# Deformable convolution with layer norms, then a top-2 mixture of experts

A Trainium2 kernel in raw Bass, and a series of changes to it. Each change is traced through the code, then its result is given.

The kernel works through 32 bands of image tiles: each band is sampled at learned offsets, projected, normalised and gated, and its rows are scattered into `routed` in DRAM, ordered by expert. A plan made on the DVE, with small PE matmuls in `bank[7]`, turns the expert counts of the first 28 bands and of the last 4 into 63 and 15 blocks of 128 rows, with padding rows written by the sync queue. For each block the sync queue loads a slot of `rows_in`, the DVE copies that expert's first-layer weights and both biases from `w_all` into one of six slots of `w_blk`, the PE and ACT run the two layers, `finish` on the DVE adds the last bias into `y`, and the Pool queue scatters `y` to `result`. The sync queue then reads `result` back in groups of four bands (the load of the eighth and last group is not printed), `combine` adds the weighted outputs to `x1`, and each group is stored. Semaphores counted per band, link, block or slot order all of this.

## The inputs

The reference program's inputs, by name, type and shape:

~~~text
x: float32 [4, 32, 32, 128]
L0_conv_w_offset: float32 [3, 3, 128, 27]
L0_conv_b_offset: float32 [27]
L0_conv_filt: float32 [128, 128, 3, 3]
L0_ffn_gate_w: float32 [128, 8]
L0_ffn_gate_b: float32 [8]
L0_ffn_W1: float32 [8, 128, 256]
L0_ffn_b1: float32 [8, 256]
L0_ffn_W2: float32 [8, 256, 128]
L0_ffn_b2: float32 [8, 128]
~~~

## The kernel

This version passes the check below. Parts that the changes do not touch are left out, as marked.

~~~python
from contextlib import ExitStack
import concourse.bass as bass
from concourse import mybir
F32 = mybir.dt.float32
BF16 = mybir.dt.bfloat16
I32 = mybir.dt.int32
U32 = mybir.dt.uint32
ALU = mybir.AluOpType
ACT = mybir.ActivationFunctionType
AX_X = mybir.AxisListType.X
P = 128
IMAGES, SIDE = 4, 32
C = 128
TAPS = 9
OFFS = 3 * TAPS
TILE = 4
TILES = SIDE // TILE
BANDS = IMAGES * SIDE // TILE
BPI = BANDS // IMAGES
REACH = 2
HALO = REACH + 1
WIN = TILE + 2 * HALO
Q = WIN * WIN
PADDED = SIDE + 2 * HALO
BORDER_ROWS = PADDED - 1
PITCH = SIDE + HALO
STRIP_ROWS = HALO + IMAGES * PITCH
WINDOW_PARTS = ((0, HALO, TILES - 1), (HALO, HALO + TILE, 0), (HALO + TILE, WIN, 1))
WINDOW_LOADS = len(WINDOW_PARTS)
ZERO_ROWS = 40
GAP_PARTS = 16
WHERE = 384
OUTSIDE = 1e4
HATS = 2 * WIN
PARTS = 3
GROUP = 32
SLOT = 2 * GROUP
PAIRS = (TAPS + 1) // 2
TT = TILE * TILE
UNITS = [512, 512, 128]
GROUPS = [3, 3, 2]
EXPERTS, HID = 8, 256
HALVES = HID // P
BLOCK = P
SPLIT = 28
PART_BANDS = (SPLIT, BANDS - SPLIT)
PART_REGION = P * BANDS
REGION_BITS = 13
REGION = 1 << REGION_BITS
IDLE = PART_REGION + P * PART_BANDS[1] + BLOCK
IDLE_ROW = (EXPERTS - 1) * REGION + IDLE
assert P * SPLIT + BLOCK <= PART_REGION and IDLE + BLOCK <= REGION
PART_BLOCKS = tuple((2 * P * n + EXPERTS * (BLOCK - 1)) // BLOCK for n in PART_BANDS)
FIRST_BLOCKS = PART_BLOCKS[0]
BLOCKS = sum(PART_BLOCKS)
ROW = C + 1
QUEUED = 4
W_B2 = HID + HALVES
W_KEPT = W_B2 + C
WROW = W_KEPT + HALVES * C
RING = 6
AHEAD = RING - 1
ROWS = 16
PAD_RUN = 8
GB = 4
BACKS = BANDS // GB
FIRST_BACKS = SPLIT // GB
assert SPLIT % GB == 0
PACK, PACK_BITS = 8, 3
WORDS = (FIRST_BLOCKS + PACK - 1) // PACK
SECOND_WORDS = (PART_BLOCKS[1] + PACK - 1) // PACK
AT_PLAN, AT_WORDS, AT_COUNT = P, 3 * P // 2, 2 * P
T_RANK, T_REGION, T_THRESH = 0, EXPERTS, 3 * EXPERTS
T_TRI = T_THRESH + SPLIT
T_INDEX = T_TRI + EXPERTS * EXPERTS
T_ROW = T_INDEX + 1
T_PACK = T_ROW + 2
T_COLS = T_PACK + WORDS
LN_C_EPS, LN_T_EPS = 1e-6, 1e-5
N_CONSTS = 9
N_EARLY = 4
N_CLEARED = 11
SLOW_LINKS = 55
# ... lines 84 to 136 left out
def program(nc, x_rows, x_tiles, w_offset, b_offset, filt, gate_w, gate_b, experts,
            rel, spread, fold, base, ident, before, table, dest, padding, out):
    with ExitStack() as ctx:
        def sb(name, shape, dt=F32):
            return ctx.enter_context(nc.sbuf_tensor(name, shape, dt))
        def sem(name):
            return ctx.enter_context(nc.semaphore(name))
        lines = nc.dram_tensor("lines", [STRIP_ROWS, SIDE, C], F32, kind="Internal").ap()
        xpad = nc.dram_tensor("xpad", [IMAGES, PADDED, PADDED, C], F32, kind="Internal").ap()
        routed = nc.dram_tensor("routed", [EXPERTS * REGION, ROW], F32, kind="Internal").ap()
        result = nc.dram_tensor("result", [2 * P * BANDS + BLOCK, C], F32, kind="Internal").ap()
# ... lines 148 to 192 left out
        S = sb("S", [Q, 2, TAPS * P])
# ... lines 194 to 211 left out
        cw = sb("cw", [P, 4, TAPS])
        corner = wide[:, :].rearrange("p (q k c) -> p q k c", q=4, k=TAPS)
        gsum = sb("gsum", [P, TAPS, C])
        lg = sb("lg", [P, 2, EXPERTS])
# ... lines 216 to 221 left out
        place = sb("place", [P, EXPERTS])
        placed = sb("placed", [P, 2, EXPERTS])
        slot_f = sb("slot_f", [P, 2])
        slot = sb("slot", [P, 2, 2], U32)
        payload = sb("payload", [P, QUEUED, 2, ROW])
        e_all = sb("e_all", [P, BANDS, EXPERTS])
        e_sum = sb("e_sum", [P, BANDS])
        share = sb("share", [P, 2, BANDS])
        count = sb("count", [P, EXPERTS])
        over_t = wide[:, BANDS * C:BANDS * C + EXPERTS * SPLIT].rearrange("p (e n) -> p e n", e=EXPERTS)
        nblk = sb("nblk", [P, EXPERTS])
        tri_t = sb("tri_t", [P, EXPERTS, EXPERTS])
        upto = sb("upto", [P, EXPERTS])
        step_to = sb("step_to", [P, EXPERTS])
        passed = sb("passed", [P, EXPERTS])
        past = sb("past", [P, EXPERTS - 1])
        blk_row = sb("blk_row", [P, 1])
        blk_at = sb("blk_at", [P, 1])
        blk_e = sb("blk_e", [P, 1])
        blk_i = sb("blk_i", [1, 2, WORDS * PACK], I32)
        words = sb("words", [1, 2, WORDS], I32)
        pad_row = sb("pad_row", [1, 2, EXPERTS], I32)
        w_blk = sb("w_blk", [P, RING, W_KEPT])
        rows_in = sb("rows_in", [P, ROWS, ROW])
        rowsT = sb("rowsT", [C, RING, BLOCK])
        hid = sb("hid", [P, RING, HALVES, BLOCK])
        y = sb("y", [P, ROWS, C])
        y_first = wide[:, 0:4 * 2 * GB * C].rearrange("p (g c d) -> p g c d", g=4, c=2)
        y_more = sb("y_more", [P, BACKS - 4, 2, GB * C])
        bank = [ctx.enter_context(nc.psum_tensor(f"bank{n}", [P, 512], F32)) for n in range(8)]
        bank4b = bank[4][:, :].bitcast(BF16)
        S_ = {}
        for name in (
            "settled tables_ready zeroed border_written gap_written padded x_in_half x_in_0 x_in_1 x_in_2 x_in_3 x1_loaded "
            "experts_loaded early_loaded consts_loaded "
            "stats8 std8 rstd8 xn_ready xn_stored_first xn_stored_rest xnT_psum xnT_ready conv_psum conv_ready fold_psum "
            "offs_ready mask_ready near_ready near_psum far_ready dve_stat8 dve_hat dve_stat dve_rstd dve_slow "
            "pool_step dist_ready hat_ready hi_ready hat3_ready hatT_psum hatT_ready y_psum x_psum y_ready S_ready "
            "win_0 win_1 win_2 win_3 samp_psum samp_act e_psum x1_ready std1_ready mean1_ready xn2_ready "
            "t_psum xn2T_ready l_psum base_free base_loaded idx_ready gathered gsum_ready g_psum samp_slow "
            "route stashed place_psum place_ready placed_ready slot_f_ready slot_ready payload_ready scat_even scat_odd "
            "exp_in exp_out warmed share_step count_psum plan_step plan_psum plan_ready words_ready idle_written pads_written "
            "rows_in_0 rows_in_1 rows_in_2 rows_in_3 rows_in_4 rows_in_5 rows_in_6 rows_in_7 rows_in_8 rows_in_9 "
            "rows_in_10 rows_in_11 rows_in_12 rows_in_13 rows_in_14 rows_in_15 w_copied "
            "rowsT_psum rowsT_ready h_psum h_ready y_psum2 y_done "
            "sent_0 sent_1 sent_2 sent_3 sent_4 sent_5 sent_6 sent_7 sent_8 sent_9 sent_10 sent_11 sent_12 sent_13 sent_14 sent_15 "
            "back_0 back_1 back_2 back_3 back_4 back_5 back_6 back_7 scaled res_step out_ready stored"
        ).split():
            S_[name] = sem(name)
        s = type("Sems", (), S_)
        block = ctx.enter_context(nc.Block())
        HEAD, STRIDE = 4, 4
        STRIDES = min(BANDS - HEAD - 3, SPLIT + 2 - HEAD) // STRIDE
        TAIL = HEAD + STRIDE * STRIDES
        def band_loop(eng, step):
            for b in range(HEAD):
                step(b, b % 2, b // QUEUED + 1, b % QUEUED)
            with eng.Fori(0, STRIDES) as i:
                for place in range(STRIDE):
                    step(i * STRIDE + (HEAD + place), place % 2, i + 2, place)
            for b in range(TAIL, BANDS):
                step(b, b % 2, b // QUEUED + 1, b % QUEUED)
        def no_band(b):
            return isinstance(b, int) and not 0 <= b < BANDS
        def settle(eng):
            eng.sem_inc(s.settled, 1)
        rows_arrived = (s.rows_in_0, s.rows_in_1, s.rows_in_2, s.rows_in_3, s.rows_in_4, s.rows_in_5, s.rows_in_6,
                        s.rows_in_7, s.rows_in_8, s.rows_in_9, s.rows_in_10, s.rows_in_11, s.rows_in_12, s.rows_in_13,
                        s.rows_in_14, s.rows_in_15)
        sent = (s.sent_0, s.sent_1, s.sent_2, s.sent_3, s.sent_4, s.sent_5, s.sent_6, s.sent_7, s.sent_8, s.sent_9,
                s.sent_10, s.sent_11, s.sent_12, s.sent_13, s.sent_14, s.sent_15)
        back_arrived = (s.back_0, s.back_1, s.back_2, s.back_3, s.back_4, s.back_5, s.back_6, s.back_7)
        def y_back(g):
            return y_first[:, g] if g < 4 else y_more[:, g - 4]
        def all_sent(eng, blocks):
            for slot in range(ROWS):
                eng.wait_ge(sent[slot], 16 * len(range(slot, blocks, ROWS)))
        PLAN_LINKS = 12
        moe_bank = (bank[0], bank[1], bank[2], bank[3], bank[5], bank[6])
        def load_words(eng, kind, part, first, end):
            eng.wait_ge(s.experts_loaded, 16 * (EXPERTS // 2))
            eng.wait_ge(s.words_ready, part + 1)
            _, held = nc.values_load_multi_w_load_instructions(
                words[0:1, part, first:end], engines=[kind], min_val=0, max_val=(1 << PACK * PACK_BITS) - 1)
            return [(word >> PACK_BITS * at) & (EXPERTS - 1) for word in held for at in range(PACK)]
        x_arrived = (s.x_in_0, s.x_in_1, s.x_in_2, s.x_in_3)
        win_arrived = (s.win_0, s.win_1, s.win_2, s.win_3)
        def image_rows(m):
            return x_nat[:, m * BPI:(m + 1) * BPI, :]
        def rows_of(ap, n):
            return ap.rearrange("(one o) -> one o", one=1).broadcast_to([P, n])
        def part_of(b):
            return 1 if isinstance(b, int) and b >= SPLIT else 0
        def is_far(eng):
            eng.wait_ge(s.far_ready, 1)
            return eng.value_load(far[0:1, 0:1], min_val=0, max_val=1)
        def at_least(eng, semaphore, value):
            if not isinstance(value, int) or value > 0:
                eng.wait_ge(semaphore, value)
        @block.sync
        def _(sp):
            def load(dst, src):
                sp.dma_start(dst, src).then_inc(s.consts_loaded, 16)
# ... lines 325 to 375 left out
            def load_experts(e):
                sp.dma_start(w_all[:, e:e + 2, :], experts[:, e:e + 2, :]).then_inc(s.experts_loaded, 16)
            store_lines(0, 0, half, s.xn_stored_first)
            store_lines(0, half, half, s.xn_stored_first)
# ... lines 380 to 405 left out
            def write_paddings(part):
                sp.wait_ge(s.plan_step, part * PLAN_LINKS + 2)
                _, rows = nc.values_load_multi_w_load_instructions(
                    pad_row[0:1, part, :], engines=[mybir.EngineType.SP], min_val=0, max_val=IDLE_ROW)
                for row in rows:
                    sp.dma_start(routed[bass.ds(row, BLOCK), :].rearrange("(p j) w -> p j w", j=PAD_RUN),
                                 padding_sb[:, :, :].bitcast(F32)).then_inc(s.pads_written, 16)
            def first_rows(part, first):
                n = min(PACK, PART_BLOCKS[part] - first)
                _, rows = nc.values_load_multi_w_load_instructions(
                    blk_i[0:1, part, first:first + n], engines=[mybir.EngineType.SP], min_val=0, max_val=IDLE_ROW)
                return rows
            def load_rows(i, row):
                slot, uses = i % ROWS, i // ROWS
                at_least(sp, sent[slot], 16 * uses)
                sp.dma_start(rows_in[:, slot, :], routed[bass.ds(row, BLOCK), :]).then_inc(rows_arrived[slot], 16)
            def part_written(part):
                sp.wait_ge(s.scat_even, 32 * ((SPLIT if part == 0 else BANDS) // 2))
                sp.wait_ge(s.scat_odd, 32 * ((SPLIT if part == 0 else BANDS) // 2))
                sp.wait_ge(s.pads_written, 16 * EXPERTS * (part + 1))
            back = result[0:2 * P * BANDS, :].rearrange("(c p g b) d -> g p c (b d)", c=2, p=P, b=GB)
            def load_back(g):
                sp.dma_start(y_back(g), back[g]).then_inc(back_arrived[g], 16)
            write_paddings(0)
            sp.wait_ge(s.idle_written, 16)
            sp.wait_ge(s.plan_ready, 1)
            rows = first_rows(0, 0)
            part_written(0)
            for i in range(FIRST_BLOCKS):
                if i > 0 and i % PACK == 0:
                    rows = first_rows(0, i)
                load_rows(i, rows[i % PACK])
                if i == 26:
                    write_paddings(1)
            sp.wait_ge(s.plan_ready, 2)
            part_written(1)
            for j in range(PART_BLOCKS[1]):
                if j % PACK == 0:
                    rows = first_rows(1, j)
                load_rows(FIRST_BLOCKS + j, rows[j % PACK])
            all_sent(sp, FIRST_BLOCKS)
            for g in range(FIRST_BACKS):
                load_back(g)
            for g in range(BACKS):
                if g == FIRST_BACKS:
                    all_sent(sp, BLOCKS)
                sp.wait_ge(s.out_ready, g + 1)
                sp.dma_start(out[:, g * GB:(g + 1) * GB, :], x1[:, g * GB:(g + 1) * GB, :]).then_inc(s.stored, 16)
            sp.wait_ge(s.stored, 16 * BACKS)
        @block.gpsimd
        def _(pool):
# ... lines 457 to 465 left out
            nc.gpsimd.memset(seen[:, 0, :], 0.0).then_inc(s.zeroed, 1)
            nc.gpsimd.memset(seen2[:, SPLIT % 2, :], 0.0).then_inc(s.zeroed, 1)
            pool.wait_ge(s.early_loaded, 16 * N_EARLY)
            pool.wait_ge(s.consts_loaded, 16 * N_CONSTS)
            nc.gpsimd.tensor_copy(spread_sb[:, :], spread_f[:, :]).then_inc(s.tables_ready, 1)
            nc.gpsimd.tensor_copy(identb_sb[:, :], ident_sb[:, :]).then_inc(s.tables_ready, 1)
            nc.gpsimd.tensor_copy(before_sb[:, :], before_f[:, :]).then_inc(s.tables_ready, 1)
            def distances(b, par):
# ... lines 474 to 478 left out
            def split(b, par):
                hi, mid, lo = (hat3[:, par, 0:TAPS, :, part * WIN:(part + 1) * WIN] for part in range(PARTS))
                h = hat[:, par, :].rearrange("p (k yx j) -> p k yx j", k=TAPS, yx=2)
                r = rest[:, par, :].rearrange("p (k yx j) -> p k yx j", k=TAPS, yx=2)
                pool.wait_ge(s.hi_ready, b + 1)
                nc.gpsimd.tensor_tensor(r, h, hi, ALU.subtract).then_inc(s.pool_step, 1)
                nc.gpsimd.tensor_tensor(mid, h, hi, ALU.subtract).then_inc(s.pool_step, 1)
                pool.wait_ge(s.pool_step, b * 2 + 2)
                nc.gpsimd.tensor_tensor(lo, r, mid, ALU.subtract).then_inc(s.hat3_ready, 1)
            def stamp(b, q):
                nc.gpsimd.tensor_copy(payload[:, q, :, C:C + 1].bitcast(I32), dest_sb[:, b, :].unsqueeze(2)
                                      ).then_inc(s.payload_ready, 1)
# ... lines 491 to 499 left out
            def send(i):
                slot = i % ROWS
                pool.wait_ge(s.y_done, i + 1)
                nc.gpsimd.indirect_dma_start(
                    result, bass.IndirectOffsetOnAxis(rows_in[:, slot, C:C + 1].bitcast(U32), 0), y[:, slot, :],
                    None, bounds_check=2 * P * BANDS - 1, oob_is_err=False
                ).then_inc(sent[slot], 16)
            pool.wait_ge(s.offs_ready, 1)
            distances(0, 0)
# ... lines 509 to 537 left out
                def step(b, par, _, q):
                    known = isinstance(b, int)
                    if not known or b + 4 < BANDS:
                        distances(b + 4, par)
                    if not known or b >= 4:
                        scatter(b - 4, par, q)
                    if not known or b >= 2:
                        stamp(b - 2, (q + 2) % QUEUED)
                    if not known or b + 3 < BANDS:
                        split(b + 3, 1 - par)
# ... lines 548 to 558 left out
        def _(act):
            def load(dst, src, loaded):
                act.dma_start(dst, src).then_inc(loaded, 16)
# ... lines 562 to 628 left out
            def sample_view(par, g):
                t0 = sum(GROUPS[:g])
                return samp[:, par, :, :].rearrange("c k (t p) -> c t k p", t=TILES)[:, t0:t0 + GROUPS[g]]
# ... lines 632 to 650 left out
            def gelu(i):
# ... lines 652 to 654 left out
                for h in range(HALVES):
                    nc.scalar.activation(hid[:, slot, h, :], moe_bank[slot][:, (1 + h) * BLOCK:(2 + h) * BLOCK], ACT.Gelu,
                                         bias=w_blk[:, slot, HID + h:HID + h + 1]).then_inc(s.h_ready, 1)
            def gelu_table(n):
                act.wait_ge(s.warmed, n)
                nc.scalar.activation(warm[:, :], ones[:, :], ACT.Gelu).then_inc(s.warmed, 1)
# ... lines 661 to 687 left out
                def step(b, par, _, q):
                    known = isinstance(b, int)
                    if not known or 1 <= b:
                        copy_y(b, par, 1)
                    if not known or 1 <= b and b + 1 < BANDS:
                        evacuate_hatT(b + 1)
                    if not known or b >= 2:
                        evacuate_tokens(b - 2, par)
                    if not known or 1 <= b:
                        copy_y(b, par, 2)
                    if not known or 1 <= b and b + 2 < BANDS:
                        hi_part(b + 2, par)
                    if not known or b + 1 < BANDS:
                        copy_y(b + 1, 1 - par, 0)
                    evacuate_samples(b, par, 0)
                    if not known or b >= 1:
                        std_band(b - 1, 1 - par)
                    evacuate_samples(b, par, 1)
                    evacuate_samples(b, par, 2)
# ... lines 707 to 738 left out
        def _(dve):
# ... lines 740 to 827 left out
            CHAIN = 6
            DVE_KIND = mybir.EngineType.DVE
            def choose(b, par, link, part=None):
                if no_band(b):
                    return
                ranks = (seen, seen2)[part_of(b) if part is None else part]
                if link == 0:
                    dve.wait_ge(s.l_psum, b + 1)
                    nc.vector.tensor_tensor(lg[:, par, :], bank[4][:, 0:EXPERTS], gb_sb[:, :], ALU.add
                                            ).then_inc(s.route, 1)
                    return
                dve.wait_ge(s.route, b * CHAIN + link)
                if link == 1:
                    settle(dve)
                    nc.vector.max(top[:, par, :], lg[:, par, :]).then_inc(s.route, 1)
                elif link == 2:
                    settle(dve)
                    nc.vector.max_index(topi[:, par, :], top[:, par, :], lg[:, par, :]).then_inc(s.route, 1)
                    nc.vector.tensor_copy(top_all[:, b, :], top[:, par, :]).then_inc(s.stashed, 1)
                elif link == 3:
                    nc.vector.tensor_tensor(
                        chosen[:, par, :, :],
                        table_sb[:, T_RANK:T_RANK + EXPERTS].unsqueeze(1).broadcast_to([P, 2, EXPERTS]),
                        topi[:, par, 0:2].unsqueeze(2).broadcast_to([P, 2, EXPERTS]), ALU.is_equal
                    ).then_inc(s.route, 1)
                elif link == 4:
                    nc.vector.tensor_tensor(both[:, par, :], chosen[:, par, 0, :], chosen[:, par, 1, :], ALU.add
                                            ).then_inc(s.route, 1)
                else:
                    at_least(dve, s.place_psum, b)
                    nc.vector.tensor_tensor(ranks[:, 1 - par, :], ranks[:, par, :], both[:, par, :], ALU.add
                                            ).then_inc(s.route, 1)
            def place_rows(b, par, link, part=None):
                if no_band(b):
                    return
                region = T_REGION + EXPERTS * (part_of(b) if part is None else part)
                if link == 0:
                    dve.wait_ge(s.place_psum, b + 1)
                    nc.vector.tensor_tensor(place[:, :], bank[4][:, WHERE:WHERE + EXPERTS],
                                            table_sb[:, region:region + EXPERTS], ALU.add).then_inc(s.place_ready, 1)
                elif link == 1:
                    dve.wait_ge(s.place_ready, b + 1)
                    nc.vector.tensor_tensor(placed[:, :, :], chosen[:, par, :, :],
                                            place[:, :].unsqueeze(1).broadcast_to([P, 2, EXPERTS]), ALU.mult
                                            ).then_inc(s.placed_ready, 1)
                elif link == 2:
                    dve.wait_ge(s.placed_ready, b + 1)
                    at_least(dve, s.slot_ready, b)
                    nc.vector.tensor_reduce(slot_f[:, :], placed[:, :, :], AX_X, ALU.add).then_inc(s.slot_f_ready, 1)
                else:
                    dve.wait_ge(s.slot_f_ready, b + 1)
                    if not isinstance(b, int) or b >= 2:
                        dve.wait_ge((s.scat_even, s.scat_odd)[par],
                                    (b // 2) * 32 if isinstance(b, int) else (b - par) * 16)
                    nc.vector.tensor_copy(slot[:, par, :], slot_f[:, :]).then_inc(s.slot_ready, 1)
            def run(chain, b, par, links):
                for link in links:
                    chain(b, par, link)
            def plan(part, link):
                if link == 0:
                    dve.wait_ge(s.count_psum, part + 1)
                    nc.vector.tensor_copy(count[:, :], bank[7][:, AT_COUNT:AT_COUNT + EXPERTS]).then_inc(s.plan_step, 1)
                    return
                if link < PLAN_LINKS:
                    dve.wait_ge(s.plan_step, part * PLAN_LINKS + link)
                else:
                    dve.wait_ge(s.plan_psum, part + 1)
                n = PART_BANDS[part]
                region = T_REGION + EXPERTS * part
                if link == 1:
                    nc.vector.tensor_tensor(pad_row[:, part, :], count[0:1, :], table_sb[0:1, region:region + EXPERTS],
                                            ALU.add).then_inc(s.plan_step, 1)
                elif link == 2:
                    nc.vector.tensor_tensor(
                        over_t[:, :, 0:n], count[:, :].unsqueeze(2).broadcast_to([P, EXPERTS, n]),
                        table_sb[:, T_THRESH:T_THRESH + n].unsqueeze(1).broadcast_to([P, EXPERTS, n]), ALU.is_gt
                    ).then_inc(s.plan_step, 1)
                elif link == 3:
                    nc.vector.tensor_reduce(nblk[:, :], over_t[:, :, 0:n], AX_X, ALU.add).then_inc(s.plan_step, 1)
                elif link == 4:
                    nc.vector.tensor_tensor(
                        tri_t[:, :, :], nblk[:, :].unsqueeze(1).broadcast_to([P, EXPERTS, EXPERTS]),
                        table_sb[:, T_TRI:T_TRI + EXPERTS * EXPERTS].rearrange("p (a b) -> p a b", a=EXPERTS), ALU.mult
                    ).then_inc(s.plan_step, 1)
                elif link == 5:
                    nc.vector.tensor_reduce(upto[:, :], tri_t[:, :, :], AX_X, ALU.add).then_inc(s.plan_step, 1)
                elif link == 6:
                    nc.vector.tensor_scalar(step_to[:, :], nblk[:, :], -float(BLOCK), float(REGION), ALU.mult, ALU.add
                                            ).then_inc(s.plan_step, 1)
                elif link == 7:
                    nc.vector.scalar_tensor_tensor(passed[:, :], upto[:, :], table_sb[:, T_INDEX:T_INDEX + 1],
                                                   step_to[:, :], ALU.is_le, ALU.mult).then_inc(s.plan_step, 1)
                elif link == 8:
                    nc.vector.tensor_reduce(blk_row[:, :], passed[:, :], AX_X, ALU.add).then_inc(s.plan_step, 1)
                elif link == 9:
                    nc.vector.tensor_scalar(blk_at[:, :], blk_row[:, :], table_sb[:, T_ROW + part:T_ROW + part + 1],
                                            float(IDLE_ROW), ALU.add, ALU.min).then_inc(s.plan_step, 1)
                elif link == 10:
                    nc.vector.tensor_scalar(past[:, :], upto[:, 0:EXPERTS - 1], table_sb[:, T_INDEX:T_INDEX + 1], None,
                                            ALU.is_le).then_inc(s.plan_step, 1)
                elif link == 11:
                    nc.vector.tensor_reduce(blk_e[:, :], past[:, :], AX_X, ALU.add).then_inc(s.plan_step, 1)
                elif link == 12:
                    nc.vector.tensor_copy(blk_i[:, part, :], bank[7][0:1, AT_PLAN:AT_PLAN + WORDS * PACK]
                                          ).then_inc(s.plan_ready, 1)
                else:
                    nc.vector.tensor_copy(words[:, part, :], bank[7][0:1, AT_WORDS:AT_WORDS + WORDS]
                                          ).then_inc(s.words_ready, 1)
            def copy_weights(i, expert):
                slot = i % RING
                at_least(dve, s.y_done, i - (RING - 1))
                nc.vector.tensor_copy(w_blk[:, slot, :], w_all[:, expert, 0:W_KEPT]).then_inc(s.w_copied, 1)
            def finish(i):
                slot = i % RING
                dve.wait_ge(s.y_psum2, i + 1)
                at_least(dve, sent[i % ROWS], 16 * (i // ROWS))
                nc.vector.tensor_tensor(y[:, i % ROWS, :], moe_bank[slot][:, 3 * BLOCK:4 * BLOCK], w_blk[:, slot, W_B2:],
                                        ALU.add).then_inc(s.y_done, 1)
            def combine(g):
                dve.wait_ge(back_arrived[g], 16)
                for j in range(GB):
                    b = g * GB + j
                    nc.vector.scalar_tensor_tensor(x1[:, b, :], y_back(g)[:, 0, j * C:(j + 1) * C], share[:, 0, b:b + 1],
                                                   x1[:, b, :], ALU.mult, ALU.add).then_inc(s.res_step, 1)
                dve.wait_ge(s.res_step, g * GB + GB)
                dve.wait_ge(s.scaled, g * GB + GB)
                kept = x1[:, g * GB:(g + 1) * GB, :].rearrange("p b c -> p (b c)")
                nc.vector.tensor_tensor(kept, kept, y_back(g)[:, 1, :], ALU.add).then_inc(s.out_ready, 1)
# ... lines 956 to 979 left out
            with dve.If(flag):
# ... lines 981 to 1029 left out
                for b in range(2):
                    gathered_band(b, b, 0)
                with dve.Fori(1, SPLIT // 2) as i:
                    gathered_band(i * 2, 0, 0)
                    gathered_band(i * 2 + 1, 1, 0)
                with dve.Fori(SPLIT // 2, BANDS // 2) as i:
                    gathered_band(i * 2, 0, 1)
                    gathered_band(i * 2 + 1, 1, 1)
                for link in range(PLAN_LINKS + 2):
                    plan(0, link)
                early = load_words(dve, DVE_KIND, 0, 0, 1)
                for i in range(AHEAD):
                    copy_weights(i, early[i])
                for i in range(2):
                    finish(i)
                    copy_weights(i + AHEAD, early[i + AHEAD])
            with dve.Else():
                def step(b, par, _, q):
                    known = isinstance(b, int)
                    other = 1 - par
                    place_rows(b - 4, par, 1)
                    hats(b + 3, other, 0)
                    if not known or b >= 1:
                        multiply(b, par, 1)
                    place_rows(b - 4, par, 2)
                    hats(b + 3, other, 1)
                    place_rows(b - 4, par, 3)
                    hats(b + 3, other, 2)
                    if not known or b >= 1:
                        multiply(b, par, 2)
                    if known and b == SPLIT + 3:
                        for link in range(6, PLAN_LINKS):
                            plan(0, link)
                    residual(b - 1, other, 0)
                    choose(b - 2, par, 0)
                    residual(b - 1, other, 1)
                    choose(b - 2, par, 1)
                    residual(b - 1, other, 2)
                    choose(b - 2, par, 2)
                    place_rows(b - 3, other, 0)
                    if not known or b + 1 < BANDS:
                        multiply(b + 1, other, 0)
                    choose(b - 2, par, 3)
                    choose(b - 2, par, 4)
                    choose(b - 2, par, 5)
                    if known and b == SPLIT + 2:
                        for link in range(6):
                            plan(0, link)
                    if known and b == SPLIT + 3:
                        plan(0, PLAN_LINKS)
                        plan(0, PLAN_LINKS + 1)
                    normalise(b - 1, other, (q + 3) % QUEUED)
                band_loop(dve, step)
# ... lines 1083 to 1091 left out
                normalise(b, 1, 3)
                early = load_words(dve, DVE_KIND, 0, 0, 1)
                copy_weights(0, early[0])
                place_rows(b - 2, 1, 0)
                choose(b - 1, 0, CHAIN - 1)
                run(place_rows, b - 2, 1, range(1, 4))
                copy_weights(1, early[1])
                run(choose, b, 1, range(5))
                copy_weights(2, early[2])
                copy_weights(3, early[3])
                copy_weights(4, early[4])
                place_rows(b - 1, 0, 0)
                choose(b, 1, CHAIN - 1)
                run(place_rows, b - 1, 0, range(1, 4))
                finish(0)
                copy_weights(AHEAD, early[AHEAD])
                run(place_rows, b, 1, range(4))
                finish(1)
                copy_weights(1 + AHEAD, early[1 + AHEAD])
            experts_of = load_words(dve, DVE_KIND, 0, 0, WORDS)[:FIRST_BLOCKS]
            for i in range(2, BLOCKS):
                finish(i)
                if i + AHEAD == FIRST_BLOCKS:
                    experts_of += load_words(dve, DVE_KIND, 1, 0, SECOND_WORDS)
                if i + AHEAD < BLOCKS:
                    copy_weights(i + AHEAD, experts_of[i + AHEAD])
                if 3 <= i < 3 + PLAN_LINKS // 2:
                    plan(1, 2 * (i - 3))
                    plan(1, 2 * (i - 3) + 1)
                if i == 10:
                    dve.wait_ge(s.stashed, BANDS)
                    nc.vector.tensor_tensor(e_all[:, :, :], top_all[:, :, :],
                                            top_all[:, :, 0:1].broadcast_to([P, BANDS, EXPERTS]), ALU.subtract
                                            ).then_inc(s.exp_in, 1)
                if i == 14:
                    plan(1, PLAN_LINKS)
                    plan(1, PLAN_LINKS + 1)
                if i == 18:
                    dve.wait_ge(s.exp_out, 1)
                    nc.vector.tensor_reduce(e_sum[:, :], e_all[:, :, :], AX_X, ALU.add).then_inc(s.share_step, 1)
                    dve.wait_ge(s.share_step, 1)
                    nc.vector.reciprocal(share[:, 0, :], e_sum[:, :]).then_inc(s.share_step, 1)
                    dve.wait_ge(s.share_step, 2)
                    nc.vector.tensor_tensor(share[:, 1, :], e_all[:, :, 1], share[:, 0, :], ALU.mult
                                            ).then_inc(s.share_step, 1)
                    dve.wait_ge(s.share_step, 3)
            for g in range(BACKS):
                combine(g)
        @block.tensor
        def _(pe):
            pe.wait_ge(s.early_loaded, 16 * N_EARLY)
            pe.wait_ge(s.zeroed, N_CLEARED)
            def transpose_image(m):
                at_least(pe, s.xnT_ready, m * 2)
                for b in range(BPI):
                    pe.wait_ge(s.xn_ready, m * BPI + b + 1)
                    last = nc.tensor.transpose(bank[b // 4][:, (b % 4) * P:(b % 4 + 1) * P],
                                               x_nat[:, m * BPI + b, :], ident_sb[:, :])
                    if b % 4 == 3:
                        last.then_inc(s.xnT_psum, 1)
            def convolve(m, h):
                pe.wait_ge(s.xnT_ready, m * 2 + 2)
                at_least(pe, s.conv_ready, (m * 2 + h - 1) * 4)
                for k in range(TAPS):
                    g = (k + h) % 4
# ... lines 1157 to 1161 left out
            def fold_groups(m, h):
                pe.wait_ge(s.conv_ready, (m * 2 + h + 1) * 4)
                if h == 0:
                    at_least(pe, s.offs_ready, m)
                for b in range(4):
                    c0 = (4 * h + b) * OFFS
                    last = nc.tensor.matmul(bank[5][:, c0:c0 + OFFS], conv_sb[:, h, b * P:(b + 1) * P], fold_sb[:, :],
                                            start=True, stop=True)
                last.then_inc(s.fold_psum, 1)
            def transpose_hats(b, par):
# ... lines 1172 to 1181 left out
            def spread_taps(par, odd):
                slot = (par + odd) % 2
                for yx, arrived in ((0, s.y_psum), (1, s.x_psum)):
                    first = GROUP * (2 * odd + yx)
                    rows = slice(first, first + PARTS * WIN)
                    nc.tensor.matmul(bank[2 * yx + slot][0:Q, 0:4 * P], spread_sb[rows, 0:Q],
                                     hatT[rows, 0:4, :].rearrange("r i t -> r (i t)"),
                                     start=True, stop=True).then_inc(arrived, 1)
            def spread_hats(b, par):
                pe.wait_ge(s.hatT_ready, b + 1)
# ... lines 1192 to 1196 left out
            def spread_last(b, par):
# ... lines 1198 to 1200 left out
                for yx, arrived in ((0, s.y_psum), (1, s.x_psum)):
                    nc.tensor.matmul(bank[2 * yx + par][0:Q, 0:P], spread_sb[:, (1 + yx) * Q:(2 + yx) * Q], hatT[:, 4, :],
                                     start=True, stop=True).then_inc(arrived, 1)
            transpose_image(0)
            for m in range(IMAGES):
# ... lines 1206 to 1222 left out
            ORDER = [0, 2, 4, 6, 1, 3, 5, 7, 8]
# ... lines 1224 to 1234 left out
            FIRST_TAPS = 5
            def project(b, par, taps, order):
                if taps[0] == 0:
                    at_least(pe, s.x1_ready, b)
                for j in taps:
                    last = nc.tensor.matmul(bank[7][:, 0:C], samp[:, par, j, :], filt_sb[:, order[j], :],
# ... lines 1241 to 1243 left out
            def samples_ready(b):
                pe.wait_ge(s.samp_act, b * 3 + 3)
            def transpose_tokens(b, q):
                pe.wait_ge(s.xn2_ready, b + 1)
                nc.tensor.transpose(bank[4][:, 0:P], payload[:, q, 0, 0:C], ident_sb[:, :]).then_inc(s.t_psum, 1)
            def gate(b, par):
                pe.wait_ge(s.xn2T_ready, b + 1)
                nc.tensor.matmul(bank[4][:, 0:EXPERTS], xn2T[:, par, :], gw_sb[:, :],
                                 start=True, stop=True).then_inc(s.l_psum, 1)
            def count_places(b, par, part=None):
                ranks = (seen, seen2)[part_of(b) if part is None else part]
                pe.wait_ge(s.route, b * 6 + 5)
                where = bank[4][:, WHERE:WHERE + EXPERTS]
                nc.tensor.matmul(where, before_sb[:, :], both[:, par, :], start=True, stop=False)
                nc.tensor.matmul(where, every_sb[:, :], ranks[:, par, :], start=False, stop=True
                                 ).then_inc(s.place_psum, 1)
            def count_part(part, after):
                pe.wait_ge(s.route, (BANDS if part else SPLIT) * 6)
                pe.wait_ge(s.x1_ready, after)
                ranks = (seen[:, SPLIT % 2, :], seen2[:, BANDS % 2, :])[part]
                nc.tensor.matmul(bank[7][:, AT_COUNT:AT_COUNT + EXPERTS], every_sb[:, :], ranks, start=True, stop=True
                                 ).then_inc(s.count_psum, 1)
            def turn_plan(part, after):
                pe.wait_ge(s.plan_step, PLAN_LINKS * (part + 1))
                pe.wait_ge(s.x1_ready, after)
                nc.tensor.matmul(bank[7][0:1, AT_PLAN:AT_PLAN + WORDS * PACK], blk_at[:, :],
                                 ident_sb[:, 0:WORDS * PACK], start=True, stop=True)
                nc.tensor.matmul(bank[7][0:1, AT_WORDS:AT_WORDS + WORDS], blk_e[:, :],
                                 table_sb[:, T_PACK:T_PACK + WORDS], start=True, stop=True).then_inc(s.plan_psum, 1)
            def transpose_rows(i):
                pe.wait_ge(rows_arrived[i % ROWS], 16 * (i // ROWS) + 16)
                at_least(pe, s.y_done, i - (RING - 1))
                nc.tensor.transpose(moe_bank[i % RING][:, 0:BLOCK], rows_in[:, i % ROWS, 0:C], ident_sb[:, :]
                                    ).then_inc(s.rowsT_psum, 1)
            def up(i):
                slot = i % RING
                pe.wait_ge(s.w_copied, i + 1)
                pe.wait_ge(s.rowsT_ready, i + 1)
                for h in range(HALVES):
                    last = nc.tensor.matmul(moe_bank[slot][:, (1 + h) * BLOCK:(2 + h) * BLOCK],
                                            w_blk[:, slot, h * P:(h + 1) * P], rowsT[:, slot, :], start=True, stop=True)
                last.then_inc(s.h_psum, 1)
            def down(i, expert):
                slot = i % RING
                pe.wait_ge(s.h_ready, i * HALVES + HALVES)
                for h in range(HALVES):
                    last = nc.tensor.matmul(moe_bank[slot][:, 3 * BLOCK:4 * BLOCK], hid[:, slot, h, :],
                                            w_all[:, expert, W_KEPT + h * C:W_KEPT + (h + 1) * C],
                                            start=(h == 0), stop=(h == HALVES - 1))
                last.then_inc(s.y_psum2, 1)
            pe.wait_ge(s.consts_loaded, 16 * N_CONSTS)
            flag = is_far(pe)
            with pe.If(flag):
                def gathered_band(b, par, part):
                    pe.wait_ge(s.gsum_ready, b + 1)
                    for k in range(TAPS):
                        if k >= 2:
                            pe.wait_ge(s.samp_slow, b * TAPS + k - 1)
                        nc.tensor.transpose(bank[k % 2][:, 0:P], gsum[:, k, :], ident_sb[:, :]
                                            ).then_inc(s.g_psum, 1)
                    pe.wait_ge(s.samp_slow, b * TAPS + TAPS)
# ... lines 1305 to 1403 left out
def kernel(x, L0_conv_w_offset, L0_conv_b_offset, L0_conv_filt, L0_ffn_gate_w, L0_ffn_gate_b,
# ... lines 1405 to 1431 left out
    args = {k: nc.dram_tensor(f"in_{k}", v.shape, mybir.dt.from_np(v.dtype), kind="ExternalInput").ap()
            for k, v in arrays.items()}
    out = nc.dram_tensor("out_tiles", (P, BANDS, C), F32, kind="ExternalOutput").ap()
# ... lines 1435 to 1439 left out
~~~

## The check

Each version is built for the chip and then run in the instruction-level simulator with its race detector on. The run must end, and the outputs must be finite and agree with the reference within bounds. A version can fail by a data race (a PSUM bank conflict among them), a semaphore race, a deadlock, NaN or inf, wrong values, a read of memory that it has not written, or a refusal by the build. The simulator fills memory that was never written with NaN and refuses most reads of bytes that still belong to an earlier tile.

## Change 1, to the kernel above

~~~diff
--- before.py
+++ after.py
@@ -60,7 +60,7 @@
 WROW = W_KEPT + HALVES * C
 RING = 6
 AHEAD = RING - 1
-ROWS = 16
+ROWS = 8
 PAD_RUN = 8
 GB = 4
 BACKS = BANDS // GB
@@ -228,7 +228,7 @@
         e_sum = sb("e_sum", [P, BANDS])
         share = sb("share", [P, 2, BANDS])
         count = sb("count", [P, EXPERTS])
-        over_t = wide[:, BANDS * C:BANDS * C + EXPERTS * SPLIT].rearrange("p (e n) -> p e n", e=EXPERTS)
+        over_t = sb("over_t", [P, EXPERTS, SPLIT])
         nblk = sb("nblk", [P, EXPERTS])
         tri_t = sb("tri_t", [P, EXPERTS, EXPERTS])
         upto = sb("upto", [P, EXPERTS])
@@ -285,11 +285,9 @@
             return isinstance(b, int) and not 0 <= b < BANDS
         def settle(eng):
             eng.sem_inc(s.settled, 1)
-        rows_arrived = (s.rows_in_0, s.rows_in_1, s.rows_in_2, s.rows_in_3, s.rows_in_4, s.rows_in_5, s.rows_in_6,
-                        s.rows_in_7, s.rows_in_8, s.rows_in_9, s.rows_in_10, s.rows_in_11, s.rows_in_12, s.rows_in_13,
-                        s.rows_in_14, s.rows_in_15)
-        sent = (s.sent_0, s.sent_1, s.sent_2, s.sent_3, s.sent_4, s.sent_5, s.sent_6, s.sent_7, s.sent_8, s.sent_9,
-                s.sent_10, s.sent_11, s.sent_12, s.sent_13, s.sent_14, s.sent_15)
+        rows_arrived = (s.rows_in_0, s.rows_in_1, s.rows_in_2, s.rows_in_3,
+                        s.rows_in_4, s.rows_in_5, s.rows_in_6, s.rows_in_7)
+        sent = (s.sent_0, s.sent_1, s.sent_2, s.sent_3, s.sent_4, s.sent_5, s.sent_6, s.sent_7)
         back_arrived = (s.back_0, s.back_1, s.back_2, s.back_3, s.back_4, s.back_5, s.back_6, s.back_7)
         def y_back(g):
             return y_first[:, g] if g < 4 else y_more[:, g - 4]
~~~

The change halves `ROWS` to eight, shortens the `rows_arrived` and `sent` tuples to match, and gives `over_t` a buffer of its own in place of a part of `wide`. Two things are to be checked: whether each slot of `rows_in` and `y` is rewritten only after the send that last read it has completed, and whether the separate `over_t` fits in SBUF beside the other buffers.

`load_rows(i, row)` waits for `sent[slot]` at `16 * uses`, with `slot, uses = i % ROWS, i // ROWS`, and `finish(i)` waits for `16 * (i // ROWS)` there before it writes `y[:, i % ROWS, :]`. `send(i)` reads both slots and adds 16. With eight slots, block 26 sits in slot 2 and waits for 48: the sends of blocks 2, 10 and 18. A slot's next send follows that `finish`, so its increments never mix, and each rewrite comes after the last send from the slot.

Eight slots do not starve the PE. `transpose_rows(i)` waits for `y_done` at `i - (RING - 1)`, so before `finish(i)` it reaches block i + 5, while a missing `send(i)` holds back no load before that of block i + 8.

Per partition, `rows_in` goes from 16 * 129 * 4 = 8256 bytes to 4128 and `y` from 8192 to 4096, which frees 8224. `over_t` takes 8 * 28 * 4 = 896, and `wide` keeps its size. The total falls by 7328 bytes below a kernel that fits.

Verdict: it passes the check.

Result: the version passed the check.

## Change 2, to the kernel above

~~~diff
--- before.py
+++ after.py
@@ -435,7 +435,7 @@
                 if i > 0 and i % PACK == 0:
                     rows = first_rows(0, i)
                 load_rows(i, rows[i % PACK])
-                if i == 26:
+                if i == 12:
                     write_paddings(1)
             sp.wait_ge(s.plan_ready, 2)
             part_written(1)
~~~

The change moves the call `write_paddings(1)` on the sync queue from after the load of block 26 to after the load of block 12. Two things are to be checked: whether `plan_step` reaches the count that call waits for without any block loaded after it, and whether the rows of `routed` it writes are disjoint from those that the loads and scatters in flight touch.

`write_paddings(1)` waits for `plan_step` at 12 + 2 = 14. Links 0 to 11 of part 0 add twelve; `plan(1, 0)` and `plan(1, 1)` add two, and the DVE issues them at `i` = 3, before `finish(4)`. Until then `y_done` is 4, and `transpose_rows(10)` needs 5. In the kernel above, which ends, the PE's count for part 1 therefore comes before `transpose_rows(10)` and needs blocks 0 to 9 only. The sync queue issues loads 0 to 12 first, none held by `sent` because `ROWS` is 16. The count arrives.

Each expert owns 8192 rows of `routed`. Part 0 with its padding ends by 128 * 28 + 128 = 3712; part 1 starts at `PART_REGION` = 4096 and, with 512 rows and 128 of padding, ends by `IDLE` = 4736. Loads 0 to 62 read part 0 or the rows from `IDLE_ROW`. Scatters of part 1 fill places below the expert's count, and `pad_row` starts at that count. The rows are disjoint, and `part_written(1)` still waits for 256 on `pads_written`.

Verdict: it passes the check.

Result: the version passed the check.

## Change 3, on top of change 1

~~~diff
--- before.py
+++ after.py
@@ -59,7 +59,6 @@
 W_KEPT = W_B2 + C
 WROW = W_KEPT + HALVES * C
 RING = 6
-AHEAD = RING - 1
 ROWS = 8
 PAD_RUN = 8
 GB = 4
@@ -261,10 +260,9 @@
             "t_psum xn2T_ready l_psum base_free base_loaded idx_ready gathered gsum_ready g_psum samp_slow "
             "route stashed place_psum place_ready placed_ready slot_f_ready slot_ready payload_ready scat_even scat_odd "
             "exp_in exp_out warmed share_step count_psum plan_step plan_psum plan_ready words_ready idle_written pads_written "
-            "rows_in_0 rows_in_1 rows_in_2 rows_in_3 rows_in_4 rows_in_5 rows_in_6 rows_in_7 rows_in_8 rows_in_9 "
-            "rows_in_10 rows_in_11 rows_in_12 rows_in_13 rows_in_14 rows_in_15 w_copied "
+            "rows_in_0 rows_in_1 rows_in_2 rows_in_3 rows_in_4 rows_in_5 rows_in_6 rows_in_7 w_copied "
             "rowsT_psum rowsT_ready h_psum h_ready y_psum2 y_done "
-            "sent_0 sent_1 sent_2 sent_3 sent_4 sent_5 sent_6 sent_7 sent_8 sent_9 sent_10 sent_11 sent_12 sent_13 sent_14 sent_15 "
+            "sent_0 sent_1 sent_2 sent_3 sent_4 sent_5 sent_6 sent_7 "
             "back_0 back_1 back_2 back_3 back_4 back_5 back_6 back_7 scaled res_step out_ready stored"
         ).split():
             S_[name] = sem(name)
@@ -297,7 +295,6 @@
         PLAN_LINKS = 12
         moe_bank = (bank[0], bank[1], bank[2], bank[3], bank[5], bank[6])
         def load_words(eng, kind, part, first, end):
-            eng.wait_ge(s.experts_loaded, 16 * (EXPERTS // 2))
             eng.wait_ge(s.words_ready, part + 1)
             _, held = nc.values_load_multi_w_load_instructions(
                 words[0:1, part, first:end], engines=[kind], min_val=0, max_val=(1 << PACK * PACK_BITS) - 1)
@@ -433,7 +430,7 @@
                 if i > 0 and i % PACK == 0:
                     rows = first_rows(0, i)
                 load_rows(i, rows[i % PACK])
-                if i == 26:
+                if i == 12:
                     write_paddings(1)
             sp.wait_ge(s.plan_ready, 2)
             part_written(1)
@@ -441,8 +438,11 @@
                 if j % PACK == 0:
                     rows = first_rows(1, j)
                 load_rows(FIRST_BLOCKS + j, rows[j % PACK])
-            all_sent(sp, FIRST_BLOCKS)
-            for g in range(FIRST_BACKS):
+                if j == ROWS - 1:
+                    all_sent(sp, FIRST_BLOCKS)
+                if 0 <= j - (ROWS - 1) < FIRST_BACKS:
+                    load_back(j - (ROWS - 1))
+            for g in range(PART_BLOCKS[1] - (ROWS - 1), FIRST_BACKS):
                 load_back(g)
             for g in range(BACKS):
                 if g == FIRST_BACKS:
@@ -889,7 +889,7 @@
                 if link < PLAN_LINKS:
                     dve.wait_ge(s.plan_step, part * PLAN_LINKS + link)
                 else:
-                    dve.wait_ge(s.plan_psum, part + 1)
+                    dve.wait_ge(s.plan_psum, 2 * part + 1 + (link - PLAN_LINKS))
                 n = PART_BANDS[part]
                 region = T_REGION + EXPERTS * part
                 if link == 1:
@@ -933,7 +933,7 @@
                                           ).then_inc(s.words_ready, 1)
             def copy_weights(i, expert):
                 slot = i % RING
-                at_least(dve, s.y_done, i - (RING - 1))
+                at_least(dve, s.h_ready, (i - (RING - 1)) * HALVES)
                 nc.vector.tensor_copy(w_blk[:, slot, :], w_all[:, expert, 0:W_KEPT]).then_inc(s.w_copied, 1)
             def finish(i):
                 slot = i % RING
@@ -1036,11 +1036,11 @@
                 for link in range(PLAN_LINKS + 2):
                     plan(0, link)
                 early = load_words(dve, DVE_KIND, 0, 0, 1)
-                for i in range(AHEAD):
+                for i in range(RING):
                     copy_weights(i, early[i])
                 for i in range(2):
                     finish(i)
-                    copy_weights(i + AHEAD, early[i + AHEAD])
+                    copy_weights(i + RING, early[i + RING])
             with dve.Else():
                 def step(b, par, _, q):
                     known = isinstance(b, int)
@@ -1097,22 +1097,21 @@
                 run(choose, b, 1, range(5))
                 copy_weights(2, early[2])
                 copy_weights(3, early[3])
-                copy_weights(4, early[4])
                 place_rows(b - 1, 0, 0)
                 choose(b, 1, CHAIN - 1)
                 run(place_rows, b - 1, 0, range(1, 4))
                 finish(0)
-                copy_weights(AHEAD, early[AHEAD])
+                copy_weights(RING, early[RING])
                 run(place_rows, b, 1, range(4))
                 finish(1)
-                copy_weights(1 + AHEAD, early[1 + AHEAD])
+                copy_weights(1 + RING, early[1 + RING])
             experts_of = load_words(dve, DVE_KIND, 0, 0, WORDS)[:FIRST_BLOCKS]
             for i in range(2, BLOCKS):
                 finish(i)
-                if i + AHEAD == FIRST_BLOCKS:
+                if i + RING == FIRST_BLOCKS:
                     experts_of += load_words(dve, DVE_KIND, 1, 0, SECOND_WORDS)
-                if i + AHEAD < BLOCKS:
-                    copy_weights(i + AHEAD, experts_of[i + AHEAD])
+                if i + RING < BLOCKS:
+                    copy_weights(i + RING, experts_of[i + RING])
                 if 3 <= i < 3 + PLAN_LINKS // 2:
                     plan(1, 2 * (i - 3))
                     plan(1, 2 * (i - 3) + 1)
@@ -1133,7 +1132,9 @@
                     nc.vector.tensor_tensor(share[:, 1, :], e_all[:, :, 1], share[:, 0, :], ALU.mult
                                             ).then_inc(s.share_step, 1)
                     dve.wait_ge(s.share_step, 3)
-            for g in range(BACKS):
+                if i >= BLOCKS - 6:
+                    combine(i - (BLOCKS - 6))
+            for g in range(6, BACKS):
                 combine(g)
         @block.tensor
         def _(pe):
@@ -1265,7 +1266,7 @@
                 pe.wait_ge(s.plan_step, PLAN_LINKS * (part + 1))
                 pe.wait_ge(s.x1_ready, after)
                 nc.tensor.matmul(bank[7][0:1, AT_PLAN:AT_PLAN + WORDS * PACK], blk_at[:, :],
-                                 ident_sb[:, 0:WORDS * PACK], start=True, stop=True)
+                                 ident_sb[:, 0:WORDS * PACK], start=True, stop=True).then_inc(s.plan_psum, 1)
                 nc.tensor.matmul(bank[7][0:1, AT_WORDS:AT_WORDS + WORDS], blk_e[:, :],
                                  table_sb[:, T_PACK:T_PACK + WORDS], start=True, stop=True).then_inc(s.plan_psum, 1)
             def transpose_rows(i):
~~~

The change copies weights a full `RING` ahead behind `h_ready`, drops the `experts_loaded` wait from `load_words`, counts both plan matmuls in `plan_psum`, and moves paddings, `load_back` and six `combine` calls earlier. Two things are to be checked: whether the DVE reads `w_all` only after the expert loads have landed, and whether the `Else` branch fills `w_blk` for every block that `up` reads.

`load_words` now waits only on `words_ready`, so the copies from `w_all` have lost the wait for the expert loads. The `Else` branch copies blocks 0 to 3, then 6 and 7, so slots 4 and 5 of `w_blk` are unwritten when `up(4)` and `up(5)` come. Both are faults, but both lie behind `words_ready`, which `plan(0, 13)` posts, and `plan(0, 12)` runs before that.

In `turn_plan` two matmuls write partition 0 of `bank[7]`: columns 128 to 191, then 192 to 199. Each now adds 1 to `plan_psum`. `plan(0, 12)` waits for 2 * 0 + 1 + 0 = 1, which the first matmul alone supplies, and then reads `bank[7][0:1, AT_PLAN:AT_PLAN + WORDS * PACK]`. The second matmul, still writing, is ordered by nothing against this read.

Different columns do not separate them. The Trainium skill, "PSUM — Partial Sum Buffer", states that two engines in one bank and one 32-partition quadrant at once collide, reads and disjoint columns included. The DVE read races the PE write on bank 7.

Verdict: it fails with a data race.

Result: the version failed with a data race.

~~~text
PsumBankConflict: PSUM bank conflict (core 0): DVE READ(bank7) and the earlier PE WRITE(bank7) both use PSUM bank 7, partitions 0-31, and nothing orders them: the earlier instruction is PE instruction #1146 and engine DVE is only synchronized with PE instructions through #1145. Two engines may not access one 2048-byte PSUM bank within the same 32-partition quadrant at the same time, reads included and whether or not their bytes overlap (here partitions 0-0 on PE and 0-0 on DVE): the bank is one single-ported RAM per partition and the hardware does not arbitrate. On trn2 the NEFF runs to completion and NRT reports TRAINIUM_NC_ERROR_TYPE_PSUM_COLLISION (NRT_EXEC_COMPLETED_WITH_ERR, code 1004), a colliding read can return corrupted data and a colliding Activation or DVE write is mostly dropped; measured for every pairing of a PE write, an Activation read or write and a DVE read or write in one block, clean across quadrants and across banks. Order the two with a semaphore wait, or put them on different banks. (neuron-cc's scheduler fences such pairs, in a pass concourse does not run; Tile serializes the accesses to each PSUM bank.)
[cut]
~~~

## Change 4, on top of change 1

~~~diff
--- before.py
+++ after.py
@@ -59,7 +59,6 @@
 W_KEPT = W_B2 + C
 WROW = W_KEPT + HALVES * C
 RING = 6
-AHEAD = RING - 1
 ROWS = 8
 PAD_RUN = 8
 GB = 4
@@ -261,10 +260,9 @@
             "t_psum xn2T_ready l_psum base_free base_loaded idx_ready gathered gsum_ready g_psum samp_slow "
             "route stashed place_psum place_ready placed_ready slot_f_ready slot_ready payload_ready scat_even scat_odd "
             "exp_in exp_out warmed share_step count_psum plan_step plan_psum plan_ready words_ready idle_written pads_written "
-            "rows_in_0 rows_in_1 rows_in_2 rows_in_3 rows_in_4 rows_in_5 rows_in_6 rows_in_7 rows_in_8 rows_in_9 "
-            "rows_in_10 rows_in_11 rows_in_12 rows_in_13 rows_in_14 rows_in_15 w_copied "
+            "rows_in_0 rows_in_1 rows_in_2 rows_in_3 rows_in_4 rows_in_5 rows_in_6 rows_in_7 w_copied "
             "rowsT_psum rowsT_ready h_psum h_ready y_psum2 y_done "
-            "sent_0 sent_1 sent_2 sent_3 sent_4 sent_5 sent_6 sent_7 sent_8 sent_9 sent_10 sent_11 sent_12 sent_13 sent_14 sent_15 "
+            "sent_0 sent_1 sent_2 sent_3 sent_4 sent_5 sent_6 sent_7 "
             "back_0 back_1 back_2 back_3 back_4 back_5 back_6 back_7 scaled res_step out_ready stored"
         ).split():
             S_[name] = sem(name)
@@ -433,7 +431,7 @@
                 if i > 0 and i % PACK == 0:
                     rows = first_rows(0, i)
                 load_rows(i, rows[i % PACK])
-                if i == 26:
+                if i == 12:
                     write_paddings(1)
             sp.wait_ge(s.plan_ready, 2)
             part_written(1)
@@ -441,8 +439,11 @@
                 if j % PACK == 0:
                     rows = first_rows(1, j)
                 load_rows(FIRST_BLOCKS + j, rows[j % PACK])
-            all_sent(sp, FIRST_BLOCKS)
-            for g in range(FIRST_BACKS):
+                if j == ROWS - 1:
+                    all_sent(sp, FIRST_BLOCKS)
+                if 0 <= j - (ROWS - 1) < FIRST_BACKS:
+                    load_back(j - (ROWS - 1))
+            for g in range(PART_BLOCKS[1] - (ROWS - 1), FIRST_BACKS):
                 load_back(g)
             for g in range(BACKS):
                 if g == FIRST_BACKS:
@@ -933,7 +934,7 @@
                                           ).then_inc(s.words_ready, 1)
             def copy_weights(i, expert):
                 slot = i % RING
-                at_least(dve, s.y_done, i - (RING - 1))
+                at_least(dve, s.h_ready, (i - (RING - 1)) * HALVES)
                 nc.vector.tensor_copy(w_blk[:, slot, :], w_all[:, expert, 0:W_KEPT]).then_inc(s.w_copied, 1)
             def finish(i):
                 slot = i % RING
@@ -1036,11 +1037,11 @@
                 for link in range(PLAN_LINKS + 2):
                     plan(0, link)
                 early = load_words(dve, DVE_KIND, 0, 0, 1)
-                for i in range(AHEAD):
+                for i in range(RING):
                     copy_weights(i, early[i])
                 for i in range(2):
                     finish(i)
-                    copy_weights(i + AHEAD, early[i + AHEAD])
+                    copy_weights(i + RING, early[i + RING])
             with dve.Else():
                 def step(b, par, _, q):
                     known = isinstance(b, int)
@@ -1097,22 +1098,21 @@
                 run(choose, b, 1, range(5))
                 copy_weights(2, early[2])
                 copy_weights(3, early[3])
-                copy_weights(4, early[4])
                 place_rows(b - 1, 0, 0)
                 choose(b, 1, CHAIN - 1)
                 run(place_rows, b - 1, 0, range(1, 4))
                 finish(0)
-                copy_weights(AHEAD, early[AHEAD])
+                copy_weights(RING, early[RING])
                 run(place_rows, b, 1, range(4))
                 finish(1)
-                copy_weights(1 + AHEAD, early[1 + AHEAD])
+                copy_weights(1 + RING, early[1 + RING])
             experts_of = load_words(dve, DVE_KIND, 0, 0, WORDS)[:FIRST_BLOCKS]
             for i in range(2, BLOCKS):
                 finish(i)
-                if i + AHEAD == FIRST_BLOCKS:
+                if i + RING == FIRST_BLOCKS:
                     experts_of += load_words(dve, DVE_KIND, 1, 0, SECOND_WORDS)
-                if i + AHEAD < BLOCKS:
-                    copy_weights(i + AHEAD, experts_of[i + AHEAD])
+                if i + RING < BLOCKS:
+                    copy_weights(i + RING, experts_of[i + RING])
                 if 3 <= i < 3 + PLAN_LINKS // 2:
                     plan(1, 2 * (i - 3))
                     plan(1, 2 * (i - 3) + 1)
@@ -1133,7 +1133,9 @@
                     nc.vector.tensor_tensor(share[:, 1, :], e_all[:, :, 1], share[:, 0, :], ALU.mult
                                             ).then_inc(s.share_step, 1)
                     dve.wait_ge(s.share_step, 3)
-            for g in range(BACKS):
+                if i >= BLOCKS - 6:
+                    combine(i - (BLOCKS - 6))
+            for g in range(6, BACKS):
                 combine(g)
         @block.tensor
         def _(pe):
~~~

The change copies weights a full `RING` of blocks ahead behind `h_ready`, moves `write_paddings(1)`, `load_back` and six `combine` calls earlier, and removes unused semaphores. Two things are to be checked: whether the copies in the `Else` branch give every block its own weights in `w_blk` before `up` reads them, and whether every reader of a `w_blk` slot is done when `copy_weights` overwrites it.

The `Else` branch copies blocks 0 to 3, runs `finish(0)`, then copies block 6 and later block 7. Blocks 4 and 5 are never copied. `up(4)` waits for `w_copied` at 5, and the fifth increment is that of `copy_weights(6)`, so slot 4 would be read unwritten. That fault needs `copy_weights(6)` to have run first.

`copy_weights(6)` writes slot 6 % 6 = 0, columns 0 to 385. Its wait is `h_ready` at (6 - 5) * 2 = 2, which means both Gelu halves of block 0 are done. That covers `up(0)` and the bias reads. The third reader is `finish(0)`, which adds `w_blk[:, slot, W_B2:]`, columns 258 to 385. It waits for `down(0)`, which itself waits for `h_ready` at 2, so the copy's wait is already met when `finish(0)` starts.

The two stand side by side on the DVE. The Trainium skill, "VectorE: DVE Perf Modes", says that an instruction which is not held starts before the earlier one has finished. No semaphore orders the write of `w_blk` after the read by `finish(0)`: a race.

Verdict: it fails with a data race.

Result: the version failed with a data race.

~~~text
RaceCondition: Single-core race (core 0)
WRITE(w_blk) without proper synchronization with prior op READ(w_blk) which is DVE instruction #836, but this WRITE is only synchronized with DVE instructions through #834.
Prior Instruction I-7064 : DVE TensorTensor wait:S[y_psum2]>=1 out=[dt.float32@y_set:[[1024, 128], [1, 128]]] in=[dt.float32@bank0_set+384:[[512, 128], [1, 128]], dt.float32@w_blk_set+258:[[2316, 128], [1, 128]]] op=AluOpType.add  update:S[y_done]++1
Current Instruction I-7066 : DVE TensorCopy out=[dt.float32@w_blk_set:[[2316, 128], [1, 386]]] in=[dt.float32@w_all_set:R[DVE_tmp_7075][[5136, 128], [1, 386]]]  update:S[w_copied]++1
~~~

## Change 5, on top of change 1

This one passes the check and is taken as given; later changes start from it.

~~~diff
--- before.py
+++ after.py
@@ -261,10 +261,9 @@
             "t_psum xn2T_ready l_psum base_free base_loaded idx_ready gathered gsum_ready g_psum samp_slow "
             "route stashed place_psum place_ready placed_ready slot_f_ready slot_ready payload_ready scat_even scat_odd "
             "exp_in exp_out warmed share_step count_psum plan_step plan_psum plan_ready words_ready idle_written pads_written "
-            "rows_in_0 rows_in_1 rows_in_2 rows_in_3 rows_in_4 rows_in_5 rows_in_6 rows_in_7 rows_in_8 rows_in_9 "
-            "rows_in_10 rows_in_11 rows_in_12 rows_in_13 rows_in_14 rows_in_15 w_copied "
+            "rows_in_0 rows_in_1 rows_in_2 rows_in_3 rows_in_4 rows_in_5 rows_in_6 rows_in_7 w_copied "
             "rowsT_psum rowsT_ready h_psum h_ready y_psum2 y_done "
-            "sent_0 sent_1 sent_2 sent_3 sent_4 sent_5 sent_6 sent_7 sent_8 sent_9 sent_10 sent_11 sent_12 sent_13 sent_14 sent_15 "
+            "sent_0 sent_1 sent_2 sent_3 sent_4 sent_5 sent_6 sent_7 "
             "back_0 back_1 back_2 back_3 back_4 back_5 back_6 back_7 scaled res_step out_ready stored"
         ).split():
             S_[name] = sem(name)
@@ -433,7 +432,7 @@
                 if i > 0 and i % PACK == 0:
                     rows = first_rows(0, i)
                 load_rows(i, rows[i % PACK])
-                if i == 26:
+                if i == 12:
                     write_paddings(1)
             sp.wait_ge(s.plan_ready, 2)
             part_written(1)
@@ -441,8 +440,11 @@
                 if j % PACK == 0:
                     rows = first_rows(1, j)
                 load_rows(FIRST_BLOCKS + j, rows[j % PACK])
-            all_sent(sp, FIRST_BLOCKS)
-            for g in range(FIRST_BACKS):
+                if j == ROWS - 1:
+                    all_sent(sp, FIRST_BLOCKS)
+                if 0 <= j - (ROWS - 1) < FIRST_BACKS:
+                    load_back(j - (ROWS - 1))
+            for g in range(PART_BLOCKS[1] - (ROWS - 1), FIRST_BACKS):
                 load_back(g)
             for g in range(BACKS):
                 if g == FIRST_BACKS:
~~~

## Change 6, on top of change 5

~~~diff
--- before.py
+++ after.py
@@ -1099,7 +1099,6 @@
                 run(choose, b, 1, range(5))
                 copy_weights(2, early[2])
                 copy_weights(3, early[3])
-                copy_weights(4, early[4])
                 place_rows(b - 1, 0, 0)
                 choose(b, 1, CHAIN - 1)
                 run(place_rows, b - 1, 0, range(1, 4))
@@ -1135,7 +1134,9 @@
                     nc.vector.tensor_tensor(share[:, 1, :], e_all[:, :, 1], share[:, 0, :], ALU.mult
                                             ).then_inc(s.share_step, 1)
                     dve.wait_ge(s.share_step, 3)
-            for g in range(BACKS):
+                if i >= BLOCKS - 6:
+                    combine(i - (BLOCKS - 6))
+            for g in range(6, BACKS):
                 combine(g)
         @block.tensor
         def _(pe):
~~~

The change deletes the call `copy_weights(4, early[4])` from the `Else` branch and runs the first six `combine` calls inside the last six iterations of the block loop. Two things are to be checked: whether `back_arrived` and `scaled` reach the counts `combine` awaits without any `finish` still behind it, and whether each block's weights are in `w_blk` when `w_copied` reaches the count `up` awaits.

`combine(g)` for g = 0 to 5 runs at `i` = 72 + g. `load_back(g)` follows `load_rows` of block 70 + g, which waits for `send(62 + g)`, ten blocks behind the `finish` just issued. `back_arrived` is thus not held by a later `finish`. What decides comes at block 4, long before iteration 72.

The `Else` branch now calls `copy_weights` for blocks 0, 1, 2 and 3, then `copy_weights(AHEAD, ...)`, which is block 5, then block 6. Each adds 1 to `w_copied`. `up(4)` waits for `w_copied` at 5, and the fifth increment is the copy of block 5 into slot 5. So `up(4)` starts and reads `w_blk[:, 4, ...]`, which no copy has written. The next copy into slot 4 is `copy_weights(10)`, issued at `i` = 5 after `finish(4)`, and `finish(4)` needs `up(4)` to have run.

The PE reads memory of `w_blk` that was never written. A second fault follows from the same count: 77 copies in all, against the 78 that `up(77)` awaits. It lies 73 blocks later.

Verdict: it reads memory that it has not written, or goes out of bounds.

Result: the version read memory that it had not written, or went out of bounds.

~~~text
RuntimeError: Attempt to read data for sbuf tensor w_blk (id: 100) accessed memory that's uninitialized
~~~

## Change 7, on top of change 5

~~~diff
--- before.py
+++ after.py
@@ -296,7 +296,6 @@
         PLAN_LINKS = 12
         moe_bank = (bank[0], bank[1], bank[2], bank[3], bank[5], bank[6])
         def load_words(eng, kind, part, first, end):
-            eng.wait_ge(s.experts_loaded, 16 * (EXPERTS // 2))
             eng.wait_ge(s.words_ready, part + 1)
             _, held = nc.values_load_multi_w_load_instructions(
                 words[0:1, part, first:end], engines=[kind], min_val=0, max_val=(1 << PACK * PACK_BITS) - 1)
@@ -1135,7 +1134,9 @@
                     nc.vector.tensor_tensor(share[:, 1, :], e_all[:, :, 1], share[:, 0, :], ALU.mult
                                             ).then_inc(s.share_step, 1)
                     dve.wait_ge(s.share_step, 3)
-            for g in range(BACKS):
+                if i >= BLOCKS - 6:
+                    combine(i - (BLOCKS - 6))
+            for g in range(6, BACKS):
                 combine(g)
         @block.tensor
         def _(pe):
~~~

The change deletes the wait on `experts_loaded` from `load_words` and runs the first six `combine` calls inside the last six iterations of the block loop. Two things are to be checked: whether every engine that reads `w_all` is still ordered after the loads that fill it, and whether `back_arrived` and `scaled` reach the counts `combine` awaits without any `finish` still behind it.

`load_experts` issues DMAs into `w_all`, two experts each, and each adds 16 to `experts_loaded`; 64 stands for all four. The deleted line in `load_words` awaited that 64. What remains is `words_ready` at 1, posted by `plan(0, 13)` on the DVE. Behind it stand `plan_psum`, `plan_step`, `count_psum` and `route`, which count plan links, matmuls and gate results, not the DMAs into `w_all`.

In the `Else` branch the next step is `copy_weights(0, early[0])`. Its own wait asks for `y_done` at 0 - 5, which `at_least` skips. It then reads `w_all[:, expert, 0:W_KEPT]`. The sync queue issues the loads, but issuing a DMA does not show that its bytes have landed; the completion count does. The DVE read of `w_all` therefore races the load of that expert, already at block 0.

`combine(g)`, at `i` = 72 + g, awaits `load_back(g)`, which follows the load of block 70 + g and so needs only `send(62 + g)`. That place comes far later and does not decide.

Verdict: it fails with a data race.

Result: the version failed with a data race.

~~~text
RaceCondition: Single-core race (core 0)
READ(w_all) without proper synchronization with prior op WRITE(w_all) that updates experts_loaded to 16, but this READ only waited on experts_loaded >= 0. The prior op is SDMA packets on HWDGE queue of SP (qSPDynamicHW) engines 0,1,2,3,4,5,6,7,8,9,10,11,12,13,14,15 (#27 on engine 0).
Prior Instruction I-87 :  SP DMACopy out=[dt.float32@w_all_set:[[5136, 128], [1, 1284]]] in=[dt.float32@in_experts_set:[[5136, 128], [1, 1284]]] queue=qSPDynamicHW mode=Copy oob_is_err=True cce_op=AluOpType.bypass single_packet=False ant_dge_precooked=True  update:S[experts_loaded]+=16
Current Instruction I-6968 : DVE TensorCopy out=[dt.float32@w_blk_set:[[2316, 128], [1, 386]]] in=[dt.float32@w_all_set:R[DVE_tmp_6975][[5136, 128], [1, 386]]]  update:S[w_copied]++1
~~~
